# A change to a kernel

A Trainium2 kernel in raw Bass. Each change is traced through the code before it is run; then its result is given, and at the end why.

## The inputs

From the reference program:

~~~python
kernel_name = 'mk_recurrent_d1_jaxref_r8_36ad3b'
~~~

The reference program's inputs, by name, type and shape:

~~~text
L0_attn_X: float32 [2, 1024, 256]
L0_attn_S_n: float32 [2, 256]
L0_attn_W_Q: float32 [256, 256]
L0_attn_hh_b: float32 [256]
L0_attn_gn_weight: float32 [256]
L0_attn_gn_bias: float32 [256]
L0_ffn_Wr: float32 [32, 256]
L0_ffn_br: float32 [32]
L0_ffn_W1: float32 [32, 128, 256]
L0_ffn_W2: float32 [32, 256, 128]
L0_ffn_Ws1: float32 [256, 256]
L0_ffn_Ws2: float32 [256, 256]
~~~

## The kernel

This version passes the check below. Parts that the changes do not touch are left out, as marked.

~~~python
import numpy as np
import concourse.bass as bass
from concourse import mybir
from contextlib import ExitStack
from functools import partial
ALU = mybir.AluOpType
ACT = mybir.ActivationFunctionType
AX = mybir.AxisListType
F32 = mybir.dt.float32
F16 = mybir.dt.float16
I32 = mybir.dt.int32
P = 128
B, T, D = 2, 1024, 256
KC = D // P
E, M = 32, 128
SH = 256
NS = SH // M
N = NS + E
G, EG = 8, E // 8
KG, K = 4, 6
CH = 512
NCH = B * T // CH
J = CH // P
NT = B * T // P
NG, GW = 32, 8
# ... lines 26 to 38 stand in the diff
def build(nc, x, wts, wr, br, wq, hh_b, gn_w, gn_b, cos, sin, ident, out, gates):
    with ExitStack() as ctx:
        def sb(name, shape, dt=F32):
            return ctx.enter_context(nc.sbuf_tensor(name, shape, dt))
# ... lines 43 to 55 stand in the diff
        hb_sb = sb("hb_sb", [P, D])
        hbs = sb("hbs", [P, D])
        gw_sb = sb("gw_sb", [P, D])
        gb_sb = sb("gb_sb", [P, D])
# ... lines 60 to 78 stand in the diff
        gsum = sb("gsum", [P, J, 2 * G])
        top_g = sb("top_g", [P, J, 8])
        gmark = sb("gmark", [P, J, 2 * G])
        gmask = sb("gmask", [P, J, G])
        masked = sb("masked", [P, J, E + 8])
        top_e = sb("top_e", [P, J, 8])
        emark = sb("emark", [P, J, E + 8])
        sel = sb("sel", [P, J, E])
        wsum = sb("wsum", [P, J])
        wrec = sb("wrec", [P, J])
        gate = sb("gate", [P, J, E])
# ... lines 90 to 92 left out
        hpre = sb("hpre", [P, D])
        hh = sb("hh", [P, D])
        hd = sb("hd", [P, D])
        hsq = sb("hsq", [P, D])
        hnorm = sb("hnorm", [P, D])
        hgain = sb("hgain", [P, D])
        gmean = sb("gmean", [P, NG])
        gvar = sb("gvar", [P, NG])
        gvare = sb("gvare", [P, NG])
        ghalf = sb("ghalf", [P, NG], I32)
        grstd = sb("grstd", [P, NG])
        gnewt = sb("gnewt", [P, NG])
        yth = sb("yth", [P, KC, CH])
        ysl = sb("ysl", [P, 2, KC, CH])
        hp = ctx.enter_context(nc.psum_tensor("hp", [P, RING, CH], F32))
        acc = ctx.enter_context(nc.psum_tensor("acc", [P, KC, CH], F32))
# ... lines 109 to 115 stand in the diff
        out_stored = sem("out_stored")
        var_ready = sem("var_ready")
# ... lines 118 to 127 stand in the diff
        gts_ready = sem("gts_ready")
        wqhi_ready = sem("wqhi_ready")
        wqlo_ready = sem("wqlo_ready")
        q_ready = sem("q_ready")
        hpre_ready = sem("hpre_ready")
        hh_ready = sem("hh_ready")
# ... lines 134 to 142 stand in the diff
        l1_done = sem("l1_done")
        relu_done = sem("relu_done")
        gated = sem("gated")
        h_done = sem("h_done")
        hi_done = sem("hi_done")
        lo_done = sem("lo_done")
        acc_done = sem("acc_done")
        yth_ready = sem("yth_ready")
        ysl_ready = sem("ysl_ready")
# ... lines 152 to 160 stand in the diff
        block = ctx.enter_context(nc.Block())
        def slot(k):
            return k % RING
        def looped(c):
            return 1, ITERS - 1 if c in (0, NCH - 2) else ITERS
        def routes(c):
# ... lines 167 to 172 stand in the diff
            with engine.Fori(first, last) as i:
                body(c, i)
            for i in range(last, ITERS):
                body(c, i)
        def settle(engine, _):
            engine.drain()
        @block.sync
        def _(sp):
# ... lines 181 to 197 stand in the diff
                  .then_inc(gate_landed[s], 16)
            def iteration(c, i):
                for s in range(BODY):
# ... lines 201 to 210 stand in the diff
        @block.gpsimd
        def _(pool):
            settled = partial(settle, pool)
            settled(nc.gpsimd.memset(power[:, :], -0.5))
            def row_rstd(n, nj):
                pool.wait_ge(var_ready, n + 1)
                nc.gpsimd.tensor_tensor(rstd[:, 0:nj], vare[:, 0:nj], power[:, 0:nj], ALU.pow)\
                  .then_inc(rstd_ready, 1)
            def group_rstd(t):
                pool.wait_ge(seed_ready, t + 1)
                for n in range(3):
# ... lines 222 to 235 stand in the diff
                t = i + c * J
                for s in range(BODY):
                    k = c * N + NS + s
                    pool.wait_ge(relu_done, i * BODY + (k + 1))
# ... lines 240 to 269 stand in the diff
                    act.wait_ge(gate_stored, (n + (J - 1)) * 16)
                nc.scalar.activation(gate_t[0:nj * E, :], bank_a[0:nj * E, 0:P], ACT.Copy).then_inc(gts_ready, 1)
                act.wait_ge(gts_ready, n + 1)
# ... lines 273 to 292 stand in the diff
                    nc.scalar.activation(yth[:, kc, :], acc[:, kc, :], ACT.Tanh, scale=0.5 / W_SCALE)\
                      .then_inc(yth_ready, 1)
            def store(c):
                act.wait_ge(rows_ready, 2 * (c + 1))
                act.dma_start(out[c].rearrange("j p d -> p j d"), xs[:, c * J:(c + 1) * J, :])\
                   .then_inc(out_stored, 16)
            def iteration(c, i):
# ... lines 300 to 361 stand in the diff
                nc.tensor.transpose(bank_a[0:nj * E, 0:P], gate[:, 0:nj, :].rearrange("p j e -> p (j e)"),
                                    id_sb[:, :]).then_inc(gt_ready, 1)
            def recurrent(c, i):
                t = i + c * J
                pe.wait_ge(gts_ready, i + (c * J + 1) if routes(c) else BATCHES)
                if not (isinstance(t, int) and t == 0):
                    pe.wait_ge(hpre_ready, t)
                cols = bass.ds(t * P, P)
                for kc in range(KC):
                    nc.tensor.matmul(bank_a[:, 0:D], xhi[:, kc, cols], wqhi[:, kc, :], start=(kc == 0), stop=False)
                    nc.tensor.matmul(bank_a[:, 0:D], xhi[:, kc, cols], wqlo[:, kc, :], start=False, stop=False)
                    mm = nc.tensor.matmul(bank_a[:, 0:D], xlo[:, kc, cols], wqhi[:, kc, :], start=False,
                                          stop=(kc == KC - 1))
                mm.then_inc(q_ready, 1)
            def first(c, i, u):
# ... lines 377 to 382 stand in the diff
                    at = bass.ds(i * (BODY * WCOLS) + (u * WCOLS + kc * M), M)
                    nc.tensor.matmul(o, whi[:, at], xhi[:, kc, cols], start=(kc == 0), stop=False)
                    nc.tensor.matmul(o, whi[:, at], xlo[:, kc, cols], start=False, stop=False)
                    mm = nc.tensor.matmul(o, wlo[:, at], xhi[:, kc, cols], start=False, stop=(kc == KC - 1))
                mm.then_inc(l1_done, 1)
            def second(c, i, u):
                peeled = isinstance(i, int)
                if peeled and i == 0 and u < 0:
                    c, u = c - 1, u + N
# ... lines 392 to 408 stand in the diff
            def transpose_rows(c):
                pe.wait_ge(ymix_ready, KC * (c + 1))
                for h, dst in enumerate((bank_a, bank_b)):
                    for q in range(2 * KC):
                        j, kc = 2 * h + q // KC, q % KC
                        mm = nc.tensor.transpose(dst[:, q * P:(q + 1) * P], ysl[:, c % 2, kc, j * P:(j + 1) * P],
                                                 id_sb[:, :])
                    mm.then_inc(yt_ready, 1)
            def iteration(c, i):
                begins = isinstance(i, int) and i == 0
                n = i + (c * J + 1)
                for s in range(BODY):
                    u = NS + s
                    first(c, i, u)
                    if not (c == 0 and begins and u < LAG):
# ... lines 424 to 435 stand in the diff
                    if s == 5 and normalises(c, i):
                        transpose_x(n + 1, 1)
# ... lines 438 to 453 stand in the diff
                    second(c, 0, u - LAG)
# ... lines 455 to 461 stand in the diff
        def _(dve):
            settled = partial(settle, dve)
            def row_stats(n, t, nj):
                for j in range(nj):
                    last = nc.vector.bn_stats(stats[:, j, :], xs[:, bass.ds(t + j, 1), :].squeeze(1))
                settled(last)
                for j in range(nj):
                    last = nc.vector.bn_aggr(mv[:, j, :], stats[:, j, :])
                settled(last)
# ... lines 471 to 494 stand in the diff
                s4 = ss[:, 0:nj, :].rearrange("p j (g e) -> p (j g) e", e=EG)
                pr = pairs[:, 0:nj * G, :]
                nc.vector.tensor_tensor(pr[:, :, 0:3], s4[:, :, 0:3], s4[:, :, 1:4], ALU.add)
                nc.vector.tensor_tensor(pr[:, :, 3:5], s4[:, :, 0:2], s4[:, :, 2:4], ALU.add)
                settled(nc.vector.tensor_tensor(pr[:, :, 5:6], s4[:, :, 0:1], s4[:, :, 3:4], ALU.add))
                settled(nc.vector.tensor_reduce(gsum[:, 0:nj, 0:G], pr.rearrange("p (j g) s -> p j g s", j=nj),
                                              AX.X, ALU.max))
                for j in range(nj):
                    last = nc.vector.max(top_g[:, j, :], gsum[:, j, 0:G])
                settled(last)
                settled(nc.vector.memset(top_g[:, 0:nj, KG:8], NONE))
                for j in range(nj):
                    last = nc.vector.match_replace(gmark[:, j, :], top_g[:, j, :], gsum[:, j, :], MARK)
                settled(last)
                settled(nc.vector.tensor_scalar(gmask[:, 0:nj, :], gmark[:, 0:nj, 0:G], MARK, None, ALU.is_ge))
                by_group = lambda a: a[:, 0:nj, 0:E].rearrange("p j (g e) -> p j g e", e=EG)
                settled(nc.vector.tensor_tensor(by_group(masked), by_group(ss),
                                              gmask[:, 0:nj, :].unsqueeze(3).broadcast_to([P, nj, G, EG]), ALU.mult))
            def pick_experts(n, nj):
                for j in range(nj):
                    last = nc.vector.max(top_e[:, j, :], masked[:, j, 0:E])
                settled(last)
                settled(nc.vector.memset(top_e[:, 0:nj, K:8], NONE))
                for j in range(nj):
                    last = nc.vector.match_replace(emark[:, j, :], top_e[:, j, :], masked[:, j, :], MARK)
                settled(last)
                settled(nc.vector.scalar_tensor_tensor(sel[:, 0:nj, :], emark[:, 0:nj, 0:E], MARK, ss[:, 0:nj, :],
                                                     ALU.is_ge, ALU.mult))
                settled(nc.vector.tensor_reduce(wsum[:, 0:nj], sel[:, 0:nj, :], AX.X, ALU.add))
                settled(nc.vector.tensor_scalar(wsum[:, 0:nj], wsum[:, 0:nj], 1e-20, None, ALU.add))
                settled(nc.vector.reciprocal(wrec[:, 0:nj], wsum[:, 0:nj]))
                if nj == 1:
                    dve.wait_ge(gt_ready, n)
                nc.vector.scalar_tensor_tensor(gate[:, 0:nj, :], sel[:, 0:nj, :], SCALE / W_SCALE ** 2,
                                               wrec[:, 0:nj].unsqueeze(2).broadcast_to([P, nj, E]),
                                               ALU.mult, ALU.mult).then_inc(gate_ready, 1)
            grouped = lambda a: a[:, :].rearrange("p (g w) -> p g w", w=GW)
            spread = lambda a: a[:, :].unsqueeze(2).broadcast_to([P, NG, GW])
            def rotate(c, i):
                t = i + c * J
                dve.wait_ge(q_ready, t + 1)
                q = bank_a[:, 0:D]
                at = i + c * J % (T // P)
                cs = cos_sb[:, bass.ds(at, 1), :].squeeze(1)
                sn = sin_sb[:, bass.ds(at, 1), :].squeeze(1)
                nc.vector.tensor_tensor(ra[:, :], q[:, 0:ROPE], cs, ALU.mult)
                by_pair = lambda a: a.rearrange("p (n two) -> p n two", two=2)
                nc.vector.tensor_tensor(by_pair(rb[:, :])[:, :, 0], by_pair(q[:, 0:ROPE])[:, :, 1],
                                        by_pair(sn)[:, :, 0], ALU.mult)
                settled(nc.vector.tensor_tensor(by_pair(rb[:, :])[:, :, 1], by_pair(q[:, 0:ROPE])[:, :, 0],
                                              by_pair(sn)[:, :, 1], ALU.mult))
                settled(nc.vector.tensor_tensor(ra[:, :], ra[:, :], rb[:, :], ALU.add))
                nc.vector.scalar_tensor_tensor(hpre[:, 0:ROPE], ra[:, :], 0.0, hbs[:, 0:ROPE], ALU.max, ALU.add)
                nc.vector.scalar_tensor_tensor(hpre[:, ROPE:D], q[:, ROPE:D], 0.0, hbs[:, ROPE:D],
# ... lines 549 to 554 stand in the diff
            def group_var(t):
                dve.wait_ge(hsq_ready, t + 1)
                settled(nc.vector.tensor_reduce(gvar[:, :], grouped(hsq), AX.X, ALU.add))
                settled(nc.vector.tensor_scalar(gvare[:, :], gvar[:, :], 1.0 / GW, 1e-5, ALU.mult, ALU.add))
                settled(nc.vector.tensor_scalar(ghalf[:, :], gvare[:, :].bitcast(I32), 1, None,
# ... lines 560 to 585 stand in the diff
                    dve.wait_ge(gated, i * BODY + (c * E + u - NS + 1))
                s = slot(k)
                nc.vector.tensor_tensor(hp[:, s, :], relu[:, s, :], hp[:, s, :], ALU.mult).then_inc(h_done, 1)
            def finish_sum(c):
                for kc in range(KC):
                    dve.wait_ge(yth_ready, KC * c + kc + 1)
                    nc.vector.scalar_tensor_tensor(ysl[:, c % 2, kc, :], yth[:, kc, :], 1.0, acc[:, kc, :],
                                                   ALU.add, ALU.mult).then_inc(ysl_ready, 1)
            def mix(c):
                b, part = c // (NCH // B), c % (NCH // B)
                dve.wait_ge(ysl_ready, KC * (c + 1))
                dve.wait_ge(hn_ready, NT // B * (b + 1))
                tiles = hn[:, :, :].rearrange("p (b j k) d -> p b j k d", b=B, k=KC)
                for kc in range(KC):
                    branch = tiles[:, b, :, kc, part * P:(part + 1) * P].rearrange("p j q -> p q j")
                    y = ysl[:, c % 2, kc, :].rearrange("p (q j) -> p q j", j=J)
                    nc.vector.scalar_tensor_tensor(y, y, 0.5 / W_SCALE, branch, ALU.mult, ALU.mult)\
                      .then_inc(ymix_ready, 1)
            def finish_rows(c):
                for h, src in enumerate((bank_a, bank_b)):
                    dve.wait_ge(yt_ready, 2 * c + h + 1)
                    rows = xs[:, c * J + 2 * h:c * J + 2 * h + 2, :]
                    nc.vector.tensor_tensor(rows, src[:, :].rearrange("p (j d) -> p j d", j=2), rows, ALU.add)\
                      .then_inc(rows_ready, 1)
            def iteration(c, i):
                begins = isinstance(i, int) and i == 0
                n = i + (c * J + 1)
# ... lines 613 to 679 stand in the diff
           L0_ffn_Wr, L0_ffn_br, L0_ffn_W1, L0_ffn_W2, L0_ffn_Ws1, L0_ffn_Ws2):
    import concourse.bacc as bacc
    from concourse.bass_utils import run_bass_kernel_spmd
    arr = lambda a: np.asarray(a)
    flat = np.ascontiguousarray
    w1 = np.concatenate([arr(L0_ffn_Ws1).reshape(NS, M, D), arr(L0_ffn_W1)])
    w2 = np.concatenate([arr(L0_ffn_Ws2).reshape(D, NS, M).transpose(1, 0, 2), arr(L0_ffn_W2)])
    w1 = w1.reshape(N, M, KC, P).transpose(3, 0, 2, 1).reshape(P, N, D)
    w2 = w2.transpose(2, 0, 1)
    inv_freq = np.float32(1.0) / np.power(np.float32(10000.0), np.arange(0, ROPE, 2, dtype=np.float32) / np.float32(ROPE))
    angle = np.repeat(np.arange(T, dtype=np.float32)[:, None] * inv_freq.astype(np.float32)[None, :], 2, axis=1)
    by_tile = lambda a: flat(a.astype(np.float32).reshape(T // P, P, ROPE).transpose(1, 0, 2))
    sign = np.tile(np.array([-1.0, 1.0]), ROPE // 2)
    arrays = {
# ... lines 694 to 700 stand in the diff
        "gn_b": arr(L0_attn_gn_bias),
        "cos": by_tile(np.cos(angle.astype(np.float64))),
        "sin": by_tile(np.sin(angle.astype(np.float64)) * sign),
        "ident": np.eye(P, dtype=np.float32),
# ... lines 705 to 707 left out
    out = nc.dram_tensor("out", (NCH, J, P, D), F32, kind="ExternalOutput").ap()
    gates = nc.dram_tensor("gates", (NCH, E, CH), F32, kind="Internal").ap()
    build(nc, *args, out, gates)
    r = run_bass_kernel_spmd(nc, [{f"in_{k}": a for k, a in arrays.items()}], core_ids=[0])
    return r.results[0]["out"].reshape(B, T, D)
~~~

## The check

Each version is built for the chip and then run in the instruction-level simulator with its race detector on. The run must end, and the outputs must be finite and agree with the reference within bounds. A version can fail by a data race, a semaphore race, a deadlock, NaN or inf, wrong values, a read of memory that it has not written, or a refusal by the build. The simulator fills memory that was never written with NaN and refuses most reads of bytes that still belong to an earlier tile.

## Change 1, to the kernel above

~~~diff
--- before.py
+++ after.py
@@ -26,13 +26,14 @@
 ROPE = 64
 WCOLS = D + D
 RING = 4
+HRING = 8
 BODY = 8
-LAG = 3
-GROUP = 2
+LAG = 4
 AHEAD = 4
 MAGIC = 0x5f3759df
 W_SCALE = 64.0
 WQ_SCALE = 256.0
+WR_SCALE = 64.0
 SCALE = 2.5
 MARK = 4.0
 NONE = -1.0
@@ -43,13 +44,18 @@
         def sem(name):
             return ctx.enter_context(nc.semaphore(name))
         xs = sb("xs", [P, NT, D])
-        xhi = sb("xhi", [P, KC, B * T], F16)
-        xlo = sb("xlo", [P, KC, B * T], F16)
+        xh = sb("xh", [P, 2, KC, B * T], F16)
+        xhi, xlo = xh[:, 0], xh[:, 1]
         whi = sb("whi", [P, N * WCOLS], F16)
         wlo = sb("wlo", [P, N * WCOLS], F16)
         hn = sb("hn", [P, NT, D])
         wr_sb = sb("wr_sb", [P, KC, E])
-        br_sb = sb("br_sb", [P, E])
+        wrhi = sb("wrhi", [P, KC, E], F16)
+        wrlo = sb("wrlo", [P, KC, E], F16)
+        br_sb = sb("br_sb", [1, E])
+        brhi = sb("brhi", [1, E], F16)
+        brlo = sb("brlo", [1, E], F16)
+        ones = sb("ones", [1, P], F16)
         wq_sb = sb("wq_sb", [P, KC, D])
         wqhi = sb("wqhi", [P, KC, D], F16)
         wqlo = sb("wqlo", [P, KC, D], F16)
@@ -60,19 +66,19 @@
         cos_sb = sb("cos_sb", [P, T // P, ROPE])
         sin_sb = sb("sin_sb", [P, T // P, ROPE])
         id_sb = sb("id_sb", [P, P])
+        id16 = sb("id16", [P, P], F16)
         power = sb("power", [P, J])
-        wst = sb("wst", [P, RING, GROUP * WCOLS])
+        wst = sb("wst", [P, RING, WCOLS])
         gate_bc = sb("gate_bc", [P, RING, CH])
         relu = sb("relu", [P, RING, CH])
-        hhi = sb("hhi", [P, RING, CH], F16)
-        hlo = sb("hlo", [P, RING, CH], F16)
+        hhi = sb("hhi", [P, HRING, CH], F16)
+        hlo = sb("hlo", [P, HRING, CH], F16)
         xn = sb("xn", [P, J, D])
-        xf = sb("xf", [P, KC, CH])
+        xn16 = sb("xn16", [P, 2, J, D], F16)
         stats = sb("stats", [P, J, 6])
         mv = sb("mv", [P, J, 2])
         vare = sb("vare", [P, J])
         rstd = sb("rstd", [P, J])
-        zs = sb("zs", [P, J, E])
         th = sb("th", [P, J, E])
         ss = sb("ss", [P, J, E])
         pairs = sb("pairs", [P, J * G, 6])
@@ -109,7 +115,9 @@
         bank_a = ctx.enter_context(nc.psum_tensor("bank_a", [P, CH], F32))
         bank_b = ctx.enter_context(nc.psum_tensor("bank_b", [P, CH], F32))
         x_landed = [sem(f"x_landed{c}") for c in range(NCH)]
-        const_landed = sem("const_landed")
+        router_landed = sem("router_landed")
+        branch_landed = sem("branch_landed")
+        consts_ready = sem("consts_ready")
         w_landed = [sem(f"w_landed{s}") for s in range(RING)]
         gate_landed = [sem(f"gate_landed{s}") for s in range(RING)]
         gate_stored = sem("gate_stored")
@@ -118,10 +126,8 @@
         rstd_ready = sem("rstd_ready")
         xn_ready = sem("xn_ready")
         xt_ready = sem("xt_ready")
-        xf_ready = sem("xf_ready")
-        xlo_ready = sem("xlo_ready")
+        xh_ready = sem("xh_ready")
         logits_ready = sem("logits_ready")
-        z_ready = sem("z_ready")
         th_ready = sem("th_ready")
         gate_ready = sem("gate_ready")
         gt_ready = sem("gt_ready")
@@ -134,9 +140,6 @@
         hd_ready = sem("hd_ready")
         hsq_ready = sem("hsq_ready")
         seed_ready = sem("seed_ready")
-        grstd_ready = sem("grstd_ready")
-        hnorm_ready = sem("hnorm_ready")
-        hgain_ready = sem("hgain_ready")
         hn_ready = sem("hn_ready")
         whi_ready = sem("whi_ready")
         wlo_ready = sem("wlo_ready")
@@ -152,9 +155,7 @@
         ymix_ready = sem("ymix_ready")
         yt_ready = sem("yt_ready")
         rows_ready = sem("rows_ready")
-        consts = 16 * 9
-        NW = N // GROUP
-        WG = GROUP * WCOLS
+        router_consts, branch_consts = 16 * 3, 16 * 6
         ITERS = E // BODY
         BATCHES = NT - J + 1
         assert ITERS == J and BODY % RING == 0
@@ -167,6 +168,8 @@
             return c < NCH - 1
         def normalises(c, i):
             return c < NCH - 2 or (c == NCH - 2 and not (isinstance(i, int) and i == ITERS - 1))
+        def splits(c, i, s):
+            return c == 0 and not (isinstance(i, int) and i == ITERS - 1 and AHEAD + NS + i * BODY + s >= N)
         def iterate(engine, c, body):
             first, last = looped(c)
             body(c, 0)
@@ -181,17 +184,24 @@
             def load_x(c):
                 sp.dma_start(xs[:, c * J:(c + 1) * J, :], x[c].rearrange("j p d -> p j d"))\
                   .then_inc(x_landed[c], 16)
-            def load_w(g, s):
-                sp.dma_start(wst[:, s, :], wts[:, bass.ds(g * WG, WG)]).then_inc(w_landed[s], 16)
+            def load_w(e, s):
+                sp.dma_start(wst[:, s, :], wts[:, bass.ds(e * WCOLS, WCOLS)]).then_inc(w_landed[s], 16)
             load_x(0)
-            for dst, src in ((id_sb[:, :], ident), (wr_sb[:, :, :], wr), (br_sb[:, :], br.partition_broadcast(P)),
-                             (wq_sb[:, :, :], wq), (hb_sb[:, :], hh_b.partition_broadcast(P)),
+            for dst, src in ((id_sb[:, :], ident), (wr_sb[:, :, :], wr), (br_sb[:, :], br)):
+                sp.dma_start(dst, src).then_inc(router_landed, 16)
+            load_w(0, 0)
+            load_w(1, 1)
+            load_x(1)
+            for e in range(2, RING):
+                load_w(e, e)
+            for dst, src in ((wq_sb[:, :, :], wq), (hb_sb[:, :], hh_b.partition_broadcast(P)),
                              (gw_sb[:, :], gn_w.partition_broadcast(P)), (gb_sb[:, :], gn_b.partition_broadcast(P)),
                              (cos_sb[:, :, :], cos), (sin_sb[:, :, :], sin)):
-                sp.dma_start(dst, src).then_inc(const_landed, 16)
-            for g in range(RING):
-                load_w(g, g)
-            for c in range(1, NCH):
+                sp.dma_start(dst, src).then_inc(branch_landed, 16)
+            for e in range(RING, AHEAD + NS):
+                sp.wait_ge(wlo_ready, e - RING + 1)
+                load_w(e, slot(e))
+            for c in range(2, NCH):
                 load_x(c)
             def load_gate(c, e, s):
                 sp.dma_start(gate_bc[:, s, :], gates[c, bass.ds(e, 1), :].broadcast_to([P, CH]))\
@@ -201,10 +211,10 @@
                     if not (isinstance(i, int) and c == 0 and i == 0 and s < RING):
                         sp.wait_ge(gated, i * BODY + (c * E + s - RING + 1))
                     load_gate(c, i * BODY + s, slot(s))
-                    if s % 2 and c == 0 and not (isinstance(i, int) and i == ITERS - 1 and s > 1):
-                        q = s // 2
-                        sp.wait_ge(wlo_ready, i * (BODY // GROUP) + (q + 1))
-                        load_w(i * (BODY // GROUP) + (RING + q), q)
+                    if splits(c, i, s):
+                        e = AHEAD + NS + s
+                        sp.wait_ge(wlo_ready, i * BODY + (e - RING + 1))
+                        load_w(i * BODY + e, slot(e))
             for c in range(NCH):
                 sp.wait_ge(gate_stored, 16 * J * (c + 1))
                 iterate(sp, c, iteration)
@@ -222,14 +232,12 @@
                     settled(nc.gpsimd.tensor_tensor(gnewt[:, :], grstd[:, :], grstd[:, :], ALU.mult))
                     settled(nc.gpsimd.tensor_tensor(gnewt[:, :], gnewt[:, :], gvare[:, :], ALU.mult))
                     settled(nc.gpsimd.tensor_scalar(gnewt[:, :], gnewt[:, :], -0.5, 1.5, ALU.mult, ALU.add))
-                    last = nc.gpsimd.tensor_tensor(grstd[:, :], grstd[:, :], gnewt[:, :], ALU.mult)
-                    if n < 2:
-                        settled(last)
-                last.then_inc(grstd_ready, 1)
+                    settled(nc.gpsimd.tensor_tensor(grstd[:, :], grstd[:, :], gnewt[:, :], ALU.mult))
             def group_affine(t):
-                pool.wait_ge(hnorm_ready, t + 1)
-                nc.gpsimd.tensor_tensor(hgain[:, :], hnorm[:, :], gw_sb[:, :], ALU.mult).then_inc(hgain_ready, 1)
-                pool.wait_ge(hgain_ready, t + 1)
+                grouped = lambda a: a[:, :].rearrange("p (g w) -> p g w", w=GW)
+                settled(nc.gpsimd.tensor_tensor(grouped(hnorm), grouped(hd),
+                                                grstd[:, :].unsqueeze(2).broadcast_to([P, NG, GW]), ALU.mult))
+                settled(nc.gpsimd.tensor_tensor(hgain[:, :], hnorm[:, :], gw_sb[:, :], ALU.mult))
                 nc.gpsimd.tensor_tensor(hn[:, bass.ds(t, 1), :].squeeze(1), hgain[:, :], gb_sb[:, :], ALU.add)\
                   .then_inc(hn_ready, 1)
             def iteration(c, i):
@@ -240,30 +248,30 @@
                     pool.wait_ge(gate_landed[slot(s)], i * (16 * BODY // RING) + 16 * ((c * E + s) // RING + 1))
                     nc.gpsimd.tensor_tensor(relu[:, slot(k), :], relu[:, slot(k), :], gate_bc[:, slot(s), :],
                                             ALU.mult).then_inc(gated, 1)
-                    if s == 1 and normalises(c, i):
+                    if s == 2 and normalises(c, i):
                         row_rstd(i + (c * J + 2), 1)
-                    if s == 6:
+                    if s == 7:
                         group_rstd(t)
-                    if s == 7:
                         group_affine(t)
             row_rstd(0, J)
             row_rstd(1, 1)
-            pool.wait_ge(const_landed, consts)
+            pool.wait_ge(branch_landed, branch_consts)
             for c in range(NCH):
                 iterate(pool, c, iteration)
         @block.scalar
         def _(act):
             def copy_x(n, t, nj):
-                cols = bass.ds(t * P, nj * P)
                 act.wait_ge(xt_ready, n + 1)
-                for kc, (dst, half) in enumerate(((bank_a, 0), (bank_b, 0)) if nj > 1 else ((bank_b, 0), (bank_b, 1))):
-                    src = dst[:, half * P:half * P + nj * P]
-                    nc.scalar.activation(xhi[:, kc, cols], src, ACT.Copy)
-                    last = nc.scalar.activation(xf[:, kc, 0:nj * P], src, ACT.Copy)
-                last.then_inc(xf_ready, 1)
+                for j in range(nj):
+                    src = hp[:, j, :] if nj > 1 else bank_b[:, :]
+                    last = nc.scalar.activation(
+                        xh[:, :, :, bass.ds((t + j) * P, P)].rearrange("p h k t -> p (h k) t"),
+                        src.bitcast(F16)[:, 0:2 * KC * P].rearrange("p (a t) -> p a t", t=P), ACT.Copy)
+                last.then_inc(xh_ready, 1)
             def tanh_z(n, nj):
-                act.wait_ge(z_ready, n + 1)
-                nc.scalar.activation(th[:, 0:nj, :], zs[:, 0:nj, :], ACT.Tanh, scale=0.5).then_inc(th_ready, 1)
+                act.wait_ge(logits_ready, n + 1)
+                nc.scalar.activation(th[:, 0:nj, :].rearrange("p j e -> p (j e)"), bank_b[:, 0:nj * E], ACT.Tanh,
+                                     scale=0.5 / WR_SCALE).then_inc(th_ready, 1)
             def store_gates(n, c, j, nj):
                 act.wait_ge(gt_ready, n + 1)
                 if nj == 1:
@@ -273,20 +281,20 @@
                 for q in range(nj):
                     act.dma_start(gates[c, :, bass.ds((j + q) * P, P)], gate_t[q * E:(q + 1) * E, :])\
                        .then_inc(gate_stored, 16)
-            def split_w(g, s, landed):
+            def split_w(e, s, landed):
                 act.wait_ge(w_landed[s], landed)
-                nc.scalar.activation(whi[:, bass.ds(g * WG, WG)], wst[:, s, :], ACT.Copy, scale=W_SCALE)\
+                nc.scalar.activation(whi[:, bass.ds(e * WCOLS, WCOLS)], wst[:, s, :], ACT.Copy, scale=W_SCALE)\
                   .then_inc(whi_ready, 1)
-            def half(k, s):
-                act.wait_ge(h_done, k)
-                nc.scalar.activation(hhi[:, s, :], hp[:, s, :], ACT.Copy).then_inc(hi_done, 1)
+            def half(i, k):
+                act.wait_ge(h_done, i * BODY + (k + 1))
+                nc.scalar.activation(hhi[:, k % HRING, :], hp[:, slot(k), :], ACT.Copy).then_inc(hi_done, 1)
             def step(c, i, u):
                 k = c * N + u
                 act.wait_ge(l1_done, i * BODY + (k + 1))
                 nc.scalar.activation(relu[:, slot(k), :], hp[:, slot(k), :], ACT.Relu,
                                      scale=1.0 / W_SCALE ** 2 if u < NS else 1.0).then_inc(relu_done, 1)
                 if k > 0:
-                    half(i * BODY + k, slot(k - 1))
+                    half(i, k - 1)
             def finish(c):
                 act.wait_ge(acc_done, c + 1)
                 for kc in range(KC):
@@ -300,62 +308,76 @@
                 t = i + c * J
                 for s in range(BODY):
                     step(c, i, NS + s)
-                    if s == 0 and isinstance(i, int) and i == 0 and c > 0:
+                    if s == LAG - 1 - NS and isinstance(i, int) and i == 0 and c > 0:
                         finish(c - 1)
+                    if s == 1 and routes(c):
+                        tanh_z(i + (c * J + 1), 1)
                     if s == 2:
-                        if routes(c):
-                            tanh_z(i + (c * J + 1), 1)
                         act.wait_ge(hpre_ready, t + 1)
                         nc.scalar.activation(hh[:, :], hpre[:, :], ACT.Tanh, scale=1.0 / WQ_SCALE)\
                           .then_inc(hh_ready, 1)
-                    if s == 4:
+                    if s == 6 and normalises(c, i):
+                        copy_x(i + (c * J + 2), i + ((c + 1) * J + 1), 1)
+                    if s == 6:
                         act.wait_ge(hd_ready, t + 1)
                         nc.scalar.activation(hsq[:, :], hd[:, :], ACT.Square).then_inc(hsq_ready, 1)
-                    if s == 6 and normalises(c, i):
-                        copy_x(i + (c * J + 2), i + ((c + 1) * J + 1), 1)
                     if s == 7 and routes(c):
                         store_gates(i + (c * J + 1), c + 1, i, 1)
                     if s == 7 and isinstance(i, int) and i == 0 and c > 1:
                         store(c - 2)
-                    if s % 2 and c == 0 and not (isinstance(i, int) and i == ITERS - 1 and s > 1):
-                        g = AHEAD + s // 2
-                        split_w(i * (BODY // GROUP) + g, slot(g), i * 16 + 16 * (g // RING + 1))
-            act.wait_ge(xt_ready, 1)
+                    if splits(c, i, s):
+                        e = AHEAD + NS + s
+                        split_w(i * BODY + e, slot(e), i * (16 * BODY // RING) + 16 * (e // RING + 1))
+            act.wait_ge(router_landed, router_consts)
+            nc.scalar.activation(id16[:, :], id_sb[:, :], ACT.Copy)
+            nc.scalar.activation(brhi[:, :], br_sb[:, :], ACT.Copy, scale=WR_SCALE)
+            nc.scalar.activation(wrhi[:, :, :], wr_sb[:, :, :], ACT.Copy, scale=WR_SCALE).then_inc(consts_ready, 1)
+            split_w(0, 0, 16)
             copy_x(0, 0, J)
-            nc.scalar.activation(wqhi[:, :, :], wq_sb[:, :, :], ACT.Copy, scale=WQ_SCALE).then_inc(wqhi_ready, 1)
-            split_w(0, 0, 16)
             tanh_z(0, J)
-            store_gates(0, 0, 0, J)
             split_w(1, 1, 16)
             copy_x(1, J, 1)
+            act.wait_ge(branch_landed, branch_consts)
+            nc.scalar.activation(wqhi[:, :, :], wq_sb[:, :, :], ACT.Copy, scale=WQ_SCALE).then_inc(wqhi_ready, 1)
+            split_w(2, 2, 16)
+            split_w(3, 3, 16)
+            store_gates(0, 0, 0, J)
             for c in range(NCH):
                 for u in range(NS):
                     step(c, 0, u)
                     if c == 0:
-                        split_w(GROUP + u, GROUP + u, 16)
+                        split_w(AHEAD + u, slot(AHEAD + u), 16 * ((AHEAD + u) // RING + 1))
                 iterate(act, c, iteration)
-            half(NCH * N, slot(NCH * N - 1))
+            half(0, NCH * N - 1)
             finish(NCH - 1)
-            for c in (NCH - 2, NCH - 1):
-                store(c)
+            store(NCH - 2)
+            store(NCH - 1)
             act.wait_ge(out_stored, 16 * NCH)
         @block.tensor
         def _(pe):
             def transpose_x(n, nj):
                 pe.wait_ge(xn_ready, n + 1)
                 if nj == 1:
-                    pe.wait_ge(z_ready, n)
-                for kc, (dst, half) in enumerate(((bank_a, 0), (bank_b, 0)) if nj > 1 else ((bank_b, 0), (bank_b, 1))):
-                    for j in range(nj):
-                        at = (half + j) * P
-                        mm = nc.tensor.transpose(dst[:, at:at + P], xn[:, j, kc * P:(kc + 1) * P], id_sb[:, :])
+                    pe.wait_ge(th_ready, n)
+                for j in range(nj):
+                    dst = (hp[:, j, :] if nj > 1 else bank_b[:, :]).bitcast(F16)
+                    for half in range(2):
+                        for kc in range(KC):
+                            at = (half * KC + kc) * P
+                            mm = nc.tensor.transpose(dst[:, at:at + P], xn16[:, half, j, kc * P:(kc + 1) * P],
+                                                     id16[:, :])
                 mm.then_inc(xt_ready, 1)
-            def router(n, nj):
-                pe.wait_ge(xlo_ready, n + 1)
-                for j in range(nj):
+            def router(n, t, nj):
+                pe.wait_ge(xh_ready, n + 1)
+                for j in range(nj):
+                    o = bank_b[:, j * E:(j + 1) * E]
+                    cols = bass.ds((t + j) * P, P)
+                    nc.tensor.matmul(o, ones[:, :], brhi[:, :], start=True, stop=False)
+                    nc.tensor.matmul(o, ones[:, :], brlo[:, :], start=False, stop=False)
                     for kc in range(KC):
-                        mm = nc.tensor.matmul(bank_b[:, j * E:(j + 1) * E], xf[:, kc, j * P:(j + 1) * P],
-                                              wr_sb[:, kc, :], start=(kc == 0), stop=(kc == KC - 1))
+                        nc.tensor.matmul(o, xhi[:, kc, cols], wrlo[:, kc, :], start=False, stop=False)
+                        nc.tensor.matmul(o, xlo[:, kc, cols], wrhi[:, kc, :], start=False, stop=False)
+                        mm = nc.tensor.matmul(o, xhi[:, kc, cols], wrhi[:, kc, :], start=False, stop=(kc == KC - 1))
                 mm.then_inc(logits_ready, 1)
             def transpose_gates(n, nj):
                 pe.wait_ge(gate_ready, n + 1)
@@ -377,6 +399,8 @@
                 k = c * N + u
                 if k >= RING:
                     pe.wait_ge(lo_done, i * BODY + (k - RING + 1))
+                if c == 0:
+                    pe.wait_ge(wlo_ready, i * BODY + (u + 1))
                 cols = slice(c * CH, (c + 1) * CH)
                 o = hp[:, slot(k), :]
                 for kc in range(KC):
@@ -392,17 +416,17 @@
                 k = c * N + u
                 pe.wait_ge(lo_done, i * BODY + (k + 1))
                 begin, end = peeled and i == 0 and u == 0, peeled and u == N - 1
-                if begin and c > 0:
-                    pe.wait_ge(ysl_ready, KC * c)
                 for kc in range(KC):
+                    if begin and c > 0:
+                        pe.wait_ge(ysl_ready, KC * (c - 1) + kc + 1)
                     at = bass.ds(i * (BODY * WCOLS) + (u * WCOLS + D + kc * P), P)
-                    nc.tensor.matmul(acc[:, kc, :], whi[:, at], hhi[:, slot(k), :],
+                    nc.tensor.matmul(acc[:, kc, :], whi[:, at], hhi[:, k % HRING, :],
                                      start=begin, stop=False, skip_group_check=True)
-                    nc.tensor.matmul(acc[:, kc, :], wlo[:, at], hhi[:, slot(k), :],
+                    nc.tensor.matmul(acc[:, kc, :], wlo[:, at], hhi[:, k % HRING, :],
                                      start=False, stop=False, skip_group_check=True)
                 for kc in range(KC):
                     at = bass.ds(i * (BODY * WCOLS) + (u * WCOLS + D + kc * P), P)
-                    mm = nc.tensor.matmul(acc[:, kc, :], whi[:, at], hlo[:, slot(k), :],
+                    mm = nc.tensor.matmul(acc[:, kc, :], whi[:, at], hlo[:, k % HRING, :],
                                           start=False, stop=end, skip_group_check=True)
                 if end:
                     mm.then_inc(acc_done, 1)
@@ -424,12 +448,12 @@
                         second(c, i, u - LAG)
                     if s == 0:
                         if routes(c):
-                            router(n, 1)
+                            router(n, i + (c + 1) * J, 1)
                         recurrent(c, i)
-                    if s == 2 and begins and c > 1:
+                    if s == 3 and begins and c > 1:
                         pe.wait_ge(hpre_ready, c * J + 1)
                         if routes(c):
-                            pe.wait_ge(z_ready, n + 1)
+                            pe.wait_ge(th_ready, n + 1)
                         transpose_rows(c - 2)
                     if s == 5 and begins and c > 1:
                         pe.wait_ge(rows_ready, 2 * (c - 1))
@@ -438,16 +462,13 @@
                     if s == 6 and routes(c):
                         pe.wait_ge(hpre_ready, i + (c * J + 1))
                         transpose_gates(n, 1)
-            pe.wait_ge(const_landed, consts)
+            pe.wait_ge(consts_ready, 2)
             transpose_x(0, J)
-            router(0, J)
+            router(0, 0, J)
             for u in range(NS):
-                if u == 0:
-                    pe.wait_ge(wlo_ready, 1)
                 first(0, 0, u)
+            transpose_x(1, 1)
             transpose_gates(0, J)
-            transpose_x(1, 1)
-            pe.wait_ge(wqlo_ready, 1)
             for c in range(NCH):
                 for u in range(NS) if c > 0 else ():
                     first(c, 0, u)
@@ -455,7 +476,8 @@
                 iterate(pe, c, iteration)
             for u in range(N - LAG, N):
                 second(NCH - 1, 0, u)
-            transpose_rows(NCH - 2)
+                if u == N - LAG:
+                    transpose_rows(NCH - 2)
             pe.wait_ge(rows_ready, 2 * (NCH - 1))
             transpose_rows(NCH - 1)
         @block.vector
@@ -471,24 +493,15 @@
                 nc.vector.tensor_scalar(vare[:, 0:nj], mv[:, 0:nj, 1], 1e-5, None, ALU.add).then_inc(var_ready, 1)
             def normalise(n, t, nj):
                 dve.wait_ge(rstd_ready, n + 1)
+                for j in range(nj):
+                    last = nc.vector.tensor_scalar(xn[:, j, :], xs[:, bass.ds(t + j, 1), :].squeeze(1),
+                                                   mv[:, j, 0:1], rstd[:, j:j + 1], ALU.subtract, ALU.mult)
+                settled(last)
                 if nj == 1:
                     dve.wait_ge(xt_ready, n)
-                for j in range(nj):
-                    last = nc.vector.tensor_scalar(xn[:, j, :], xs[:, bass.ds(t + j, 1), :].squeeze(1),
-                                                   mv[:, j, 0:1], rstd[:, j:j + 1], ALU.subtract, ALU.mult)
-                last.then_inc(xn_ready, 1)
-            def low_x(n, t, nj):
-                dve.wait_ge(xf_ready, n + 1)
-                cols = bass.ds(t * P, nj * P)
-                for kc, (dst, half) in enumerate(((bank_a, 0), (bank_b, 0)) if nj > 1 else ((bank_b, 0), (bank_b, 1))):
-                    last = nc.vector.tensor_tensor(xlo[:, kc, cols], dst[:, half * P:half * P + nj * P],
-                                                   xhi[:, kc, cols], ALU.subtract)
-                last.then_inc(xlo_ready, 1)
-            def add_bias(n, nj):
-                dve.wait_ge(logits_ready, n + 1)
-                nc.vector.tensor_tensor(zs[:, 0:nj, :], bank_b[:, 0:nj * E].rearrange("p (j e) -> p j e", j=nj),
-                                        br_sb[:, :].unsqueeze(1).broadcast_to([P, nj, E]), ALU.add)\
-                  .then_inc(z_ready, 1)
+                settled(nc.vector.tensor_copy(xn16[:, 0, 0:nj, :], xn[:, 0:nj, :]))
+                nc.vector.tensor_tensor(xn16[:, 1, 0:nj, :], xn[:, 0:nj, :], xn16[:, 0, 0:nj, :], ALU.subtract)\
+                  .then_inc(xn_ready, 1)
             def pick_groups(n, nj):
                 dve.wait_ge(th_ready, n + 1)
                 settled(nc.vector.tensor_scalar(ss[:, 0:nj, :], th[:, 0:nj, :], 0.5, 0.5, ALU.mult, ALU.add))
@@ -549,6 +562,8 @@
                                                ALU.max, ALU.add).then_inc(hpre_ready, 1)
             def group_mean(t):
                 dve.wait_ge(hh_ready, t + 1)
+                if not (isinstance(t, int) and t == 0):
+                    dve.wait_ge(hn_ready, t)
                 settled(nc.vector.tensor_reduce(gmean[:, :], grouped(hh), AX.X, ALU.add))
                 nc.vector.scalar_tensor_tensor(grouped(hd), spread(gmean), -1.0 / GW, grouped(hh), ALU.mult, ALU.add)\
                   .then_inc(hd_ready, 1)
@@ -560,26 +575,21 @@
                                               ALU.logical_shift_right))
                 nc.vector.tensor_scalar(grstd[:, :].bitcast(I32), ghalf[:, :], -1.0, float(MAGIC),
                                         ALU.mult, ALU.add).then_inc(seed_ready, 1)
-            def group_scale(c, i):
-                t = i + c * J
-                dve.wait_ge(grstd_ready, t + 1)
-                if not (isinstance(t, int) and t == 0):
-                    dve.wait_ge(hgain_ready, t)
-                nc.vector.tensor_tensor(grouped(hnorm), grouped(hd), spread(grstd), ALU.mult)\
-                  .then_inc(hnorm_ready, 1)
-            def split_w(g, s):
-                dve.wait_ge(whi_ready, g + 1)
-                cols = bass.ds(g * WG, WG)
+            def split_w(e, s):
+                dve.wait_ge(whi_ready, e + 1)
+                cols = bass.ds(e * WCOLS, WCOLS)
                 nc.vector.scalar_tensor_tensor(wlo[:, cols], wst[:, s, :], W_SCALE, whi[:, cols],
                                                ALU.mult, ALU.subtract).then_inc(wlo_ready, 1)
-            def half(k, s):
-                dve.wait_ge(hi_done, k)
-                nc.vector.tensor_tensor(hlo[:, s, :], hp[:, s, :], hhi[:, s, :], ALU.subtract)\
+            def half(i, k):
+                dve.wait_ge(hi_done, i * BODY + (k + 1))
+                nc.vector.tensor_tensor(hlo[:, k % HRING, :], hp[:, slot(k), :], hhi[:, k % HRING, :], ALU.subtract)\
                   .then_inc(lo_done, 1)
             def step(c, i, u):
                 k = c * N + u
                 if k > 0:
-                    half(i * BODY + k, slot(k - 1))
+                    half(i, k - 1)
+                if c > 0 and isinstance(i, int) and i == 0 and u == LAG - 1:
+                    finish_sum(c - 1)
                 if u < NS:
                     dve.wait_ge(relu_done, k + 1)
                 else:
@@ -613,67 +623,62 @@
                 t = i + c * J
                 for s in range(BODY):
                     step(c, i, NS + s)
-                    if s == 0 and begins and c > 0:
-                        finish_sum(c - 1)
-                    if s == 0 and routes(c):
-                        add_bias(n, 1)
-                    if s == 0 and normalises(c, i):
-                        row_stats(n + 1, t + (J + 1), 1)
                     if s == 0:
                         rotate(c, i)
-                    if s == 2 and normalises(c, i):
-                        normalise(n + 1, t + (J + 1), 1)
+                    if s == 1 and normalises(c, i):
+                        row_stats(n + 1, t + (J + 1), 1)
                     if s == 2 and routes(c):
                         pick_groups(n, 1)
-                    if s == 3:
-                        group_mean(t)
-                    if s == 3 and begins and c > 1:
+                    if s == 3 and normalises(c, i):
+                        normalise(n + 1, t + (J + 1), 1)
+                    if s == 4 and begins and c > 1:
                         finish_rows(c - 2)
                     if s == 4 and routes(c):
                         pick_experts(n, 1)
                     if s == 5:
+                        group_mean(t)
+                    if s == 6:
                         group_var(t)
-                    if s == 6 and normalises(c, i):
-                        low_x(n + 1, t + (J + 1), 1)
-                    if s == 7:
-                        group_scale(c, i)
-                    if s % 2 and c == 0 and not (isinstance(i, int) and i == ITERS - 1 and s > 1):
-                        g = AHEAD + s // 2
-                        split_w(i * (BODY // GROUP) + g, slot(g))
+                    if splits(c, i, s):
+                        e = AHEAD + NS + s
+                        split_w(i * BODY + e, slot(e))
             nc.vector.memset(gsum[:, :, G:2 * G], NONE)
-            settled(nc.vector.memset(masked[:, :, E:E + 8], NONE))
+            nc.vector.memset(ones[:, :], 1.0)
+            nc.vector.memset(masked[:, :, E:E + 8], NONE)
             dve.wait_ge(x_landed[0], 16)
             row_stats(0, 0, J)
+            dve.wait_ge(consts_ready, 1)
+            nc.vector.scalar_tensor_tensor(brlo[:, :], br_sb[:, :], WR_SCALE, brhi[:, :], ALU.mult, ALU.subtract)
+            nc.vector.scalar_tensor_tensor(wrlo[:, :, :], wr_sb[:, :, :], WR_SCALE, wrhi[:, :, :],
+                                           ALU.mult, ALU.subtract).then_inc(consts_ready, 1)
             normalise(0, 0, J)
-            low_x(0, 0, J)
             split_w(0, 0)
-            dve.wait_ge(const_landed, consts)
-            add_bias(0, J)
+            dve.wait_ge(x_landed[1], 16)
+            row_stats(1, J, 1)
             pick_groups(0, J)
             pick_experts(0, J)
+            split_w(1, 1)
+            normalise(1, J, 1)
+            dve.wait_ge(wqhi_ready, 1)
             nc.vector.tensor_scalar(hbs[:, :], hb_sb[:, :], WQ_SCALE, None, ALU.mult)
-            dve.wait_ge(wqhi_ready, 1)
             nc.vector.scalar_tensor_tensor(wqlo[:, :, :], wq_sb[:, :, :], WQ_SCALE, wqhi[:, :, :],
                                            ALU.mult, ALU.subtract).then_inc(wqlo_ready, 1)
-            split_w(1, 1)
-            dve.wait_ge(x_landed[1], 16)
-            row_stats(1, J, 1)
-            normalise(1, J, 1)
-            low_x(1, J, 1)
+            split_w(2, 2)
+            split_w(3, 3)
             for c in range(2, NCH):
                 dve.wait_ge(x_landed[c], 16)
             for c in range(NCH):
                 for u in range(NS):
                     step(c, 0, u)
                     if c == 0:
-                        split_w(GROUP + u, GROUP + u)
+                        split_w(AHEAD + u, slot(AHEAD + u))
                     if u == 0 and c > 1:
                         mix(c - 2)
                 iterate(dve, c, iteration)
-            half(NCH * N, slot(NCH * N - 1))
+            half(0, NCH * N - 1)
             mix(NCH - 2)
+            finish_rows(NCH - 2)
             finish_sum(NCH - 1)
-            finish_rows(NCH - 2)
             mix(NCH - 1)
             finish_rows(NCH - 1)
 def kernel(L0_attn_X, L0_attn_S_n, L0_attn_W_Q, L0_attn_hh_b, L0_attn_gn_weight, L0_attn_gn_bias,
@@ -694,7 +699,7 @@
         "x": flat(arr(L0_attn_X).reshape(NCH, J, P, D)),
         "wts": flat(np.concatenate([w1, w2], axis=2).reshape(P, N * WCOLS)),
         "wr": flat(arr(L0_ffn_Wr).T.reshape(KC, P, E).transpose(1, 0, 2)),
-        "br": arr(L0_ffn_br),
+        "br": arr(L0_ffn_br).reshape(1, E),
         "wq": flat(arr(L0_attn_W_Q).reshape(KC, P, D).transpose(1, 0, 2)),
         "hh_b": arr(L0_attn_hh_b),
         "gn_w": arr(L0_attn_gn_weight),
~~~

### Trace

1. Hunks in order.
- Constants: `HRING = 8`, `LAG` 3→4, `GROUP` removed, `WR_SCALE` added.
- Buffers: `xh` holds `xhi`/`xlo`. New are `wrhi`, `wrlo`, `brhi`, `brlo`, `ones`, `id16`, `xn16`. `wst` is one expert per slot, `hhi`/`hlo` have 8 slots, `xf` and `zs` go.
- Semaphores: `const_landed` splits into `router_landed` (48) and `branch_landed` (96). `consts_ready` and `xh_ready` are new. `xf_ready`, `xlo_ready`, `z_ready`, `grstd_ready`, `hnorm_ready`, `hgain_ready` go. `splits` is new.
- SP: new load order, one weight load per expert.
- Pool: takes over `hnorm`, with drains; `row_rstd` moves to s == 2, group work to s == 7.
- ACT: `copy_x` reads fp16 from `hp`/`bank_b`, `tanh_z` reads `bank_b`, prologue reordered.
- PE: fp16 transposes, fp16 router with bias matmuls, per-expert `wlo_ready` wait, per-kc `ysl_ready` wait. The prologue drops `pe.wait_ge(wqlo_ready, 1)`.
- DVE: `xn16` split, `low_x`/`add_bias`/`group_scale` removed, `finish_sum` moved into `step`, prologue reordered.
- Host: `br` becomes [1, E].

2. SBUF growth. `hhi`/`hlo` +8 KiB, `xn16` +4 KiB, small tiles under 1 KiB. `wst` falls from 16 to 8 KiB, `xf` frees 4 KiB, `zs` 0.5 KiB. The net change is under +1 KiB; lines 90 to 92 are left out, so no total can be formed. PSUM stays at 4+2+1+1 = 8 banks.

3. Operands. The transposes take fp16 in and write an fp16 view: 4×128×2 B = 1 KiB per bank, unit step, even runs. The Trainium skill, "PSUM — Partial Sum Buffer", says a transpose writes its input dtype uncast, and warns that 2-byte outputs land correctly only as aligned even pairs, which holds here. ACT reads PSUM as fp16 at element alignment. The bias matmul has K = 1 with both operands on partition 0. Router group j opens with `start=True` after group j−1 has finished, so only bits are cleared and the earlier sums stay.

4. Weight ring. N = 34. The prologue loads 0..5, and 4 and 5 follow `wlo_ready` 1 and 2. The loop loads 8i+6+s: 6..29 for i = 0..2, and at i = 3 only s < 4, giving 30..33. ACT's landed count `i*32 + 16*(e//4+1)`: expert 6 needs 32 (second load of slot 2), expert 14 needs 32+32 = 64 (fourth load), expert 33 needs 96+16·3 = 144 (ninth load of slot 1). SP reloads slot(e) only after `wlo_ready` e−3, the DVE read of expert e−4, so one DMA is in flight per slot semaphore. The counts agree.

5. Prologue PSUM. `transpose_x(0, J)` fills `hp` banks 0..3, `copy_x(0)` raises `xh_ready` 1, and `router(0)` waits on it before `first(0,0,0)` overwrites bank 0. `transpose_x(1,1)` writes `bank_b` after `th_ready` 1, which ACT raises on its read. `consts_ready` reaches 1 from ACT (`wrhi`, last of three) and 2 from DVE, which waited for 1 first, so PE's wait for 2 needs both. `id16`, `brhi`, `ones`, `brlo` are written earlier on the engines that raise it.

6. Prologue deadlock? ACT: `split_w(0)`, `copy_x(0)` (xt 1), `tanh_z(0)`, `split_w(1)`, `copy_x(1)` (xt 2). PE: `first` u=0 (wlo 1), u=1 (wlo 2), `transpose_x(1,1)` (xn 2). DVE: `split_w(0)`, `pick_groups` (th 1), `split_w(1)` (whi 2), `normalise(1)` (rstd 2, xt 1). Each wait is met by an earlier item. `store_gates(0)` needs gt 1, which follows gate_ready 1. No cycle appears.

7. `h` ring. PE order: first0, first1, then s=0 first2, s=1 first3, s=2 first4 and second0. `first(k)` waits `lo_done` k−3, and `second(k−4)` waits the same count. `hhi[k % 8]` in the loop is constant under +8i. ACT overwrites slot k%8 at step k+1, after `l1_done` k+2. second(k−8) issues right after first(k−4), and the Trainium skill, "TensorE: Matmul & The Clock Gate", states that matmuls finish in program order. That closes the overwrite.

8. `acc` hand-over. second(c−1, 33) follows first(c, u=3), s=1. ACT `finish` runs at s == 1, after step u=3. DVE `finish_sum` sits in step u=3, after half(u=2), whose `hi_done` ACT raises inside step u=3, before `finish`. PE `begin` at u=4 waits `ysl_ready` 2(c−1)+kc+1 per bank. Ordered, without a cycle.

9. The removed wait `pe.wait_ge(wqlo_ready, 1)`. Writers: ACT `activation(wqhi...)​.then_inc(wqhi_ready, 1)`, DVE `scalar_tensor_tensor(wqlo...).then_inc(wqlo_ready, 1)`. Reader: `recurrent(0, 0)` at s=0, `matmul(bank_a[:, 0:D], xhi[:, kc, cols], wqlo[:, kc, :], ...)`. Does another wait cover the write? PE waits before it: `first(0,0,2)` has `pe.wait_ge(wlo_ready, 3)`. The third `wlo_ready` increment is DVE `split_w(2, 2)`, which follows the `wqlo` write in DVE's stream. The PSUM page calls the VectorE queue strict FIFO; it gives no statement that an increment on a later DVE instruction covers an earlier one's writes. The single `then_inc` on the last instruction of a run, as in `rotate`, relies on that. `wqhi` is covered explicitly: DVE waits `wqhi_ready` before `split_w(2)`. Likewise `hbs` is read by `rotate` only after `q_ready` 1, downstream of the same increment. The gap is closed if in-order completion on DVE holds.

10. `bank_b` in the loop, n = i+4c+1. Router n at s=0 waits `xh_ready` n+1; ACT tanh at s=1; `transpose_rows` at s=3 waits `th_ready` n+1 and `hpre_ready`; `transpose_x(n+1)` at s=5 waits `rows_ready`, `th_ready` n+1 and `xn_ready` n+2 (DVE s=3). DVE `finish_rows` at s=4 runs after step u=6, and of `lo_done` PE s=3 needs only half(u=1). No cycle. `normalise` waits `xt_ready` n before overwriting `xn16`.

11. Group chain. Pool at s=7 reads `gvare`, `grstd`, `hd`. DVE `group_mean(t)` waits `hn_ready` t before rewriting `hd`, and `group_var` follows it. ACT rewrites `hh` after `hpre_ready` t+1, raised after `group_mean(t−1)`. DVE s=6 `group_var` waits `hsq_ready`, raised at ACT s=6 after `copy_x` (xt from PE s=5); ACT step u=8 needs half(k=4 onward) and `h_done` of u=7, both earlier. Pool's `gated` for the next s=0 is delayed only. `mix(c−2)` needs `hn_ready` 8(b+1): `mix(0)` at c=2, u=0 needs 8, raised at the end of chunk 1. Met.

12. Same-engine neighbours. `settled` left the last memset, but `row_stats` drains next. `pick_groups` rewrites `ss` after `th_ready`; ACT rewrites `th` after `logits_ready`, downstream of `xn_ready`, raised after `pick_groups`. `tanh_z(1)` follows `xn_ready` 2, raised in the prologue, also after `pick_groups(0)`. `row_stats(1)` overwrites `mv` and `vare` after `normalise(0)`'s drain and its `rstd_ready` wait. Pool's `row_rstd(1)` rewrites `rstd` after `var_ready` 2, likewise later. DVE waits on `branch_landed` only through `wqhi_ready`, which covers `hb_sb`, `cos_sb`, `sin_sb`.

13. Tail. `transpose_rows(2)` needs `ymix_ready` 6 from `mix(2)`, then `finish_rows(2)`, then `finish_sum(3)` after `acc_done` 4. `bank_a` was last read by `rotate(15)`, earlier on DVE than `mix(2)`. Ordered.

14. Weighing. No count fails and no cycle forms. The riskiest access is PE's read of `wqlo` with its own wait removed, closed by `pe.wait_ge(wlo_ready, i * BODY + (u + 1))` at u = 2. A race report there, or a refusal of the fp16 PSUM view, remains possible. The forecast is a pass.

Verdict before the run: it passes the check (chance of passing: 66 in 100).

### Result

The version failed with a data race.

~~~text
PsumBankConflict: PSUM bank conflict (core 0): PE WRITE(hp) and the earlier Activation READ(hp) both use PSUM bank 2, partitions 0-31, and nothing orders them: the earlier instruction is Activation instruction #43 and engine PE is only synchronized with Activation instructions through #41.
Prior Instruction I-1441 : ACT Activation wait:S[h_done]>=7 out=[dt.float16@hhi_set+3072:[[4096, 128], [1, 512]]] in=[dt.float32@hp_set+1024:[[2048, 128], [1, 512]], 0, 1, 0] func=ActivationFunctionType.Copy  update:S[hi_done]++1
Current Instruction I-2387 :  PE Matmult out=[dt.float32@hp_set+1024:[[2048, 128], [1, 512]]] in=[dt.float16@xh_set:[[8192, 128], [1, 512]], dt.float16@whi_set:R[PE_tmp_2385][[17408, 128], [1, 128]]] start_tensor_calc=True stop_tensor_calc=False tile_size=(128, 128) tile_position=(0, 0) 
~~~

## Trying a fix

The prior instruction is ACT's `half` for k = 6: it waits `h_done` >= 7, reads `hp` slot 2 and writes `hhi` slot 6. The current one is PE's looped `first` at c = 0, u = 2; at i = 1 it is expert 10, also slot 2. The guard `if k >= RING:` tests k = c * N + u = 2, which leaves out `i * BODY`, so no `lo_done` wait is emitted. With `LAG = 3`, the preceding `second` for expert 6 waited `lo_done` 7 and hid this. `LAG = 4` makes it expert 5, with `lo_done` 6. Slot 3, u = 3, has the same gap. The repair must supply the wait wherever `i` is not the integer 0. The guard is the place, since restoring `LAG` would undo the change. The count is already right: 8 + 2 - 4 + 1 = 7.

~~~diff
--- before.py
+++ after.py
@@ -398,5 +398,5 @@
             def first(c, i, u):
                 k = c * N + u
-                if k >= RING:
+                if k >= RING or not (isinstance(i, int) and i == 0):
                     pe.wait_ge(lo_done, i * BODY + (k - RING + 1))
                 if c == 0:
~~~

`lo_done` 7 follows DVE's `half` for expert 6, which waits `hi_done` 7 from the ACT read in the message, so both readers finish first; u = 3 gets 8. DVE raises these counts in steps 7 and 8, which need only older `first` calls, so no cycle forms. The constant -1 beside a looped `i` resembles SP's existing `gated` count. No buffer grows. The risk left is a second fault in the large change that this early race hid. Chance of passing: 82 in 100.

The patched version passed the check.

The run confirms that the guard was the fault: with the wait emitted on the later trips of chunk 0, the check passes and no second fault shows. It does not show what a chip does, as the patched version was not run on one. The patch cures the fault. It adds waits only for u = 2 and 3 on the later trips of chunk 0, where the guard skipped them. The try's sentence that slot 3, u = 3, has the same gap holds for the skipped wait but not for the race. At s = 0, before `first` for u = 3, `recurrent` waits for `gts_ready` 2 at i = 1. ACT raises that count after its `half` for expert 8, which waits `h_done` 9, and DVE raises `h_done` 9 after its own `half` for expert 7. Both readers of slot 3 are therefore already ordered, on the later trips too, and only the wait at u = 2 closes a race; the one at u = 3 is redundant. The patch gives up no part of the change, and leaves no printed twin of the slip.

## Why change 1 failed

The rule comes from the message and agrees with the Trainium skill, "PSUM — Partial Sum Buffer": two engines on one bank and quadrant at once raise a collision error and read wrong data, so a chip would be exposed too (not run). Before the change the unchanged guard already skipped these waits, and `second`, three experts behind, made them good: its `lo_done` counts of 7 and 8 stood ahead of the writes to slots 2 and 3.

The trace in hindsight. Step 7 went wrong: "`first(k)` waits `lo_done` k−3, and `second(k−4)` waits the same count." Its first half treated k as the running expert index and assumed that the wait is always emitted. Its second half is true, but `second(k−4)` issues after `first(k)` and cannot protect that write. The step then turned to the `hhi` ring and did not carry the guard of `hp[:, slot(k), :]` into a later trip.

Running chunk 0 at i = 1, s = 0 would have shown it: the latest `lo_done` count that PE has waited for by then is 6.

Step 14's "No count fails" is false for the same reason. It ranked the removed `pe.wait_ge(wqlo_ready, 1)`, examined in step 9, as the main risk. The patched version also lacks that wait, and the check accepted it. The counts in steps 2 and 4 recount correctly.

To carry over. When a pipeline lag such as `LAG` grows, recompute for the second loop trip which semaphore count frees each PSUM ring slot. Check whether a build-time guard that skips the wait ignores the loop index and was covered only by the lagging stage's wait.
